# A change to a kernel

A Trainium2 kernel in raw Bass. Each change is traced through the code before it is run; then its result is given, and at the end why.

## The inputs

From the reference program:

~~~python
kernel_name = 'mk_cond_resid_d2_seqx_r4_aac9f7'
~~~

The reference program's inputs, by name, type and shape:

~~~text
x: float32 [8, 512, 256]
cond_256: float32 [8, 64]
L0_cond_Wqkv: float32 [768, 256]
L0_cond_bqkv: float32 [768]
L0_cond_Wout: float32 [256, 256]
L0_cond_bout: float32 [256]
L0_cond_Wc1: float32 [256, 320]
L0_cond_bc1: float32 [256]
L0_cond_Wc2: float32 [16, 256]
L0_cond_bc2: float32 [16]
L0_cond_We1: float32 [256, 64]
L0_cond_be1: float32 [256]
L0_cond_We2: float32 [256, 256]
L0_cond_be2: float32 [256]
L0_cond_ln_g: float32 [256]
L0_cond_ln_b: float32 [256]
L1_cond_rms_w: float32 [256]
L1_cond_wg_W: float32 [256, 8]
L1_cond_wg_b: float32 [8]
L1_cond_gg_W: float32 [64, 8]
L1_cond_gg_b: float32 [8]
L1_cond_W1: float32 [8, 256, 512]
L1_cond_b1: float32 [8, 512]
L1_cond_W2: float32 [8, 512, 512]
L1_cond_b2: float32 [8, 512]
L1_cond_W3: float32 [8, 512, 256]
L1_cond_b3: float32 [8, 256]
~~~

## The kernel

This version passes the check below. Parts that the changes do not touch are left out, as marked.

~~~python
import math
from contextlib import ExitStack
import numpy as np
import concourse.bass as bass
from concourse import mybir
P = 128
B, S, E = 8, 512, 256
H, HD = 16, 16
CD = 64
NX, M = 8, 512
T = B * S
ET = E // P
TT = S // P
G = 4
NG = H // G
HW = 32
SUM = HD
# ... lines 18 to 29 left out
TS = 256
TILES_MAX = 2 * T // TS + NX - 1
CAP = T + TS
ROW = E + 16
VW = E + HD
CW, DEST = E, E + NX
# ... lines 36 to 40 left out
WSCALE = 16.0
MT = M // P
SUB = TS // P
SNAPSHOT = B - 3
EARLY = (2 * (SNAPSHOT + 1) * S - NX * (TS - 1)) // TS + 1
# ... lines 46 to 48 left out
F16 = mybir.dt.float16
# ... lines 50 to 86 left out
def program(nc, dram, out):
    with ExitStack() as ctx:
        def sb(name, shape, dt=F32):
            return ctx.enter_context(nc.sbuf_tensor(name, shape, dt))
        banks = [ctx.enter_context(nc.psum_tensor(f"bank{i}", [P, 512], F32)) for i in range(8)]
        xs = nc.dram_tensor("xs", [NX * CAP + TS, ROW], F32).ap()
        parts_dram = nc.dram_tensor("parts_dram", [2, 2 * E, S], F16).ap()
        model(nc, ctx, dram, sb, banks, xs, parts_dram, out)
# ... lines 95 to 101 left out
def after(engine, semaphore, count):
    if not (isinstance(count, int) and count == 0):
        engine.wait_ge(semaphore, count)
# ... lines 105 to 121 left out
    15: [("c1", 1, 1)],
}
SETUP_PLAN = {-27: ["cond"], -18: ["wog"], -17: ["fp"], 1: ["fpT"], 2: ["gg"], 3: ["field"], 5: ["fa"]}
# ... lines 125 to 130 stand in the diff
TAIL = {0: [("ot", 3)], 1: [("at", 1)], 2: [("op", 0), ("op", 1)], 3: [("op", 2), ("op", 3)], 7: [("count", 0)]}
TABLE_AT = {(FINAL - 2, 0): 0, (FINAL - 2, 1): 1, (FINAL - 1, 0): 2, (FINAL - 1, 1): 3,
            (FINAL, 0): 4, (FINAL, 1): 5, (FINAL + 1, 0): 6}
RANK_AT = {FINAL + 6 + 2 * n: (1 + n // 2, n % 2) for n in range(2 * AHEAD - 1)}
SPLIT_AT = {FINAL + 4 + n: (n // 4, n % 4) for n in range(4 * AHEAD)}
# ... lines 136 to 164 left out
def model(nc, ctx, dram, sb, banks, xs, parts_dram, out):
    def sem(name):
        return ctx.enter_context(nc.semaphore(name))
    arena = sb("arena", [P, NX, 2, WEIGHTS], F16)
# ... lines 169 to 177 stand in the diff
    y = sb("y", [P, 2, SUB, E])
    tag = sb("tile_tag", [P, 2, SUB, ROW - E])
    y_dest = sb("y_dest", [P, 2, SUB], I32)
# ... lines 181 to 192 left out
    high, low, at = {}, {}, 0
    for n in SPLIT:
        width = VW if n == "wv" else E
        high[n], low[n] = (carve(raw_words.bitcast(F16), at + c * ET * width, [P, ET, width]) for c in range(2))
        at += 2 * ET * width
    lg = carve(raw_words, at // 2, [B, S])
    owned = [carve(raw_words, at // 2 + S, [P, EARLY, NX]), carve(raw_words, 0, [P, TILES_MAX + 2, 2 * NX])]
    product_of = [carve(raw_words, at // 2 + S + EARLY * NX, [P, EARLY, NX]),
                  carve(raw_words, 2 * NX * (TILES_MAX + 2), [P, TILES_MAX + 2, 2 * NX])]
    early = hh[0][:, :, :, :].rearrange("p r m n -> p (r m n)").bitcast(F32)
# ... lines 203 to 209 stand in the diff
    b3_words = b3[:, :, :].rearrange("p x e -> p (x e)")
    oT, vsum, bvx = carve(b3_words, 0, [P, S]), carve(b3_words, S, [P, E]), carve(b3_words, S + E, [P, VW])
    shift = carve(b3_words[:, S + E + VW:S + E + VW + S].bitcast(F16), 0, [G, 2, S])
# ... lines 213 to 218 left out
    w = {n: carve(region_, at, SHAPES[n]) for region_, at, n in (
        (pr_words, 0, "wq"), (pr_words, ET * E, "wk"), (hl_words[1], 0, "pe"), (x_words, 0, "bo"))}
    w.update(wo=wox[:, :, 0:E], bv=bvx[:, 0:E], b3=b3)
    for name, words, at in (("small", small, 0), ("cond", hl_words[0], 0), ("norm", hh_words, 0),
                            ("coh", pr_words, 2 * ET * E), ("field", pr_words, 4 * ET * E)):
# ... lines 224 to 234 left out
    ident = sb("ident16", [P, P], F16)
    ones16, tri16 = sb("ones16", [P, P], F16), sb("tri16", [P, P], F16)
    mx = sb("mx", [P, 2, TT, G])
# ... lines 238 to 244 stand in the diff
    squared_rows = sb("squared", [P, TT, E], BF16)
    squared = [squared_rows[:, t, :] for t in range(TT)]
    ssq, ms, rstd, power = (sb(n, [P, TT]) for n in ("ssq", "ms", "rstd", "power"))
    best_logit, total, inverse, first_key, second_key = (
        sb(n, [P, TT]) for n in ("best_logit", "total", "inverse", "first_key", "second_key"))
    top = sb("top", [P, 2, TT])
    hot = sb("hot", [P, 2, TT, NX])
    logit, gate, left, key, row, part = (sb(n, [P, TT, NX]) for n in ("logit", "gate", "left", "key", "row", "part"))
    both = sb("both", [P, TT, NX], F16)
    picked = sb("picked", [P, 2, TT, NX])
    NO = TILES_MAX + 2
# ... lines 256 to 261 left out
    tables = [{n: sb(f"{n}{c}", [P, size], I32) for n in ("expert", "rank", "row")} for c, size in enumerate((EARLY, NO))]
    def entry(name, i):
        late = not isinstance(i, int) or i >= EARLY
        return tables[late][name][0:1, bass.ds(i, 1)]
    x_in, xr_in = sem("x_in"), sem("xr_in")
    first_in, second_in, third_in, fourth_in = (sem(n + "_in") for n in ("first", "second", "third", "fourth"))
    w_high, w_low, wg_set, wgr_set, boc_set = sem("w_high"), sem("w_low"), sem("wg_set"), sem("wgr_set"), sem("boc_set")
    cleared, ones_set, bank_cleared = sem("cleared"), sem("ones_set"), sem("bank_cleared")
    max_set, field_exp, field_set = sem("max_set"), sem("field_exp"), sem("field_set")
    fp_set = sem("fp_set")
    x_hi, x_lo = sem("x_hi"), sem("x_lo")
    parts_high, parts_done = sem("parts_high"), sem("parts_done")
    parts_out, stack_in = sem("parts_out"), sem("stack_in")
    lower_out, lower_in = sem("lower_out"), sem("lower_in")
    a_ready, a_read, b_ready, b_read = sem("a_ready"), sem("a_read"), sem("b_ready"), sem("b_read")
    mx_split, shift_in = sem("mx_split"), sem("shift_in")
    slots_free, out_copied = sem("slots_free"), sem("out_copied")
    misc_ready, misc_read = [sem("ready0"), sem("ready1")], [sem("read0"), sem("read1")]
    z_ready, ez_ready, coh_set = sem("z_ready"), sem("ez_ready"), sem("coh_set")
    fv_set, faded, xr_ready = sem("fv_set"), sem("faded"), sem("xr_ready")
    gates_kept = sem("gates_kept")
    squares, logit_link, logits_set, gate_exp = sem("squares"), sem("logit_link"), sem("logits_set"), sem("gate_exp")
    best_set, hot_set, row_link, picked_set = sem("best_set"), sem("hot_set"), sem("row_link"), sem("picked_set")
    v_set, vhalf_set, vpart_set = sem("v_set"), sem("vhalf_set"), sem("vpart_set")
    marked, placed, scattered = sem("marked"), sem("placed"), sem("scattered")
    slot_set = sem("slot_set")
# ... lines 288 to 294 stand in the diff
    lo = [sem(f"lo{i}") for i in range(2)]
    y_made, y_done, y_out = sem("y_made"), sem("y_done"), [sem("y_out0"), sem("y_out1")]
    tag_in = [sem(f"tag_in{i}") for i in range(2)]
    b3_in = sem("b3_in")
# ... lines 299 to 305 stand in the diff
        for i in range(UNROLLED):
            body(i, i % 2, i // 2 + 1)
        engine.wait_ge(late_set, 1)
        with engine.Fori(0, (TILES_MAX - UNROLLED) // 2) as pair:
# ... lines 310 to 315 left out
    def lows_before(rank, half):
        return 4 * (rank - 1) + 2 * half + 2
    def evicted(engine, t):
        side, no = USES[t]
        engine.wait_ge(misc_read[side], no + 1)
    @block.sync
    def _(sp):
        def load(names, done):
            for n in names:
                sp.dma_start(w[n][tuple(slice(None) for _ in w[n].shape)], dram[n]).then_inc(done, 16)
        def load_x(b):
            sp.dma_start(xT[:, :, :], dram["xT"][:, :, b * S:(b + 1) * S]).then_inc(x_in, 16)
        def write_parts(n, b):
            i, done = PROJECTIONS[n], lower_out if b == 0 and n < 2 else parts_out
            sp.wait_ge(parts_done, 4 * b + n + 1)
            after(sp, stack_in, READS * b)
# ... lines 332 to 335 left out
        def read_first_stacks():
            for upper, written, done in ((0, lower_out, lower_in), (1, parts_out, stack_in)):
                pairs = slice(upper * PAIRS // 2, (upper + 1) * PAIRS // 2)
# ... lines 339 to 341 left out
        def read_stacks(b, j):
# ... lines 343 to 345 left out
            read_stack(b, j, slice(0, PAIRS), stack_in)
        def read_stack(b, j, pairs, done):
            for half in range(2):
                r = slice(half * ROW_HALF + j * HD, half * ROW_HALF + (j + 1) * HD)
                for stack, c, first in ((q, Q_PARTS[j], 0), (k, K_PARTS[j], E)):
                    here = parts_dram[c][first:first + E, :].rearrange("(i two d) n -> two d i n", two=2, d=HD)
                    sp.dma_start(stack[r, b % 2, pairs, :], here[half][:, pairs, :]).then_inc(done, 16)
        def store_shift(g, b):
            evicted(sp, ("mt", g, b))
            for half in range(2):
                r = half * ROW_HALF + STACK
                sp.dma_start(q[r:r + 1, b % 2, 2 * g:2 * g + 2, :], shift[2 * half:2 * half + 2, g % 2, :])\
                    .then_inc(shift_in, 16)
        def keep_rows(b):
            evicted(sp, ("op", 3, b))
            sp.dma_start(out[b * S:(b + 1) * S, :].rearrange("(t p) e -> p t e", p=P), rows[:, :, 0:E])\
                .then_inc(rows_kept, 16)
        def load_rank(rank, half):
            if rank > 0:
                sp.wait_ge(split_lo, lows_before(rank, half))
# ... lines 366 to 374 stand in the diff
        def fill(end):
            sp.dma_start(xs[bass.ds(end, S + TS), :].rearrange("(p r) n -> p r n", r=PADS), dram["pads"])\
                .then_inc(filled, 16)
# ... lines 378 to 384 left out
        for s in range(FIRST, LAST):
# ... lines 386 to 402 left out
            if s == -1:
                sp.dma_start(xs[NX * CAP:NX * CAP + TS, :].rearrange("(p r) n -> p r n", r=TS // P),
                             dram["pads"][:, 0:TS // P, :]).then_inc(filled, 16)
            if s == FINAL + 2:
                sp.wait_ge(early_set, 1)
                evicted(sp, ("c1", 1, B - 1))
                load_rank(0, 0)
                load_rank(0, 1)
            if s in RANK_AT:
# ... lines 412 to 438 stand in the diff
                sp.wait_ge(v_set, TT * B)
                sp.wait_ge(shift_in, 32 * B * NG)
                sp.dma_start(b3[:, :, :], dram["b3"]).then_inc(b3_in, 16)
            if r is not None and r + 1 < NX:
# ... lines 443 to 445 left out
            if now is not None and 4 <= now < 8:
                sp.wait_ge(ends_set, 1)
                for e in range(2 * (i - 4), 2 * (i - 3)):
                    fill(sp.value_load(iend[0:1, e:e + 1], min_val=0, max_val=NX * CAP - S - TS))
            if now == UNROLLED - 1:
                sp.wait_ge(scattered, 16 * 2 * TT * B)
        turns(sp, body)
        for par in range(2):
            sp.wait_ge(tag_in[par], 16 * ((TILES_MAX + 1 - par) // 2))
        sp.wait_ge(tile_in, 16 * (TILES_MAX + 2))
        sp.wait_ge(rows_kept, 16 * B)
        sp.wait_ge(filled, 16 * (NX + 1))
    @block.gpsimd
    def _(pool):
        def split_x(b):
            pool.wait_ge(x_hi, b + 1)
            nc.gpsimd.tensor_tensor(x_low[:, b % 2, :, :], xT[:, :, :], x_high[:, b % 2, :, :], ALU.subtract)\
                .then_inc(x_lo, 1)
        def split_projection(i, b):
            evicted(pool, ("pj", i, b))
            after(pool, parts_out, written_before(b))
# ... lines 467 to 470 left out
            nc.gpsimd.tensor_tensor(parts[:, 1, i, :], full[:, i, :], parts[:, 0, i, :], ALU.subtract)\
                .then_inc(parts_done, 1)
        def fade(i, b):
            evicted(pool, ("ot", 2 * i + 1, b))
            c = slice(i * E // 2, (i + 1) * E // 2)
            pool.wait_ge(fv_set, b + 1)
            nc.gpsimd.tensor_tensor(att[:, :, c], att[:, :, c], fv[:, :, c], ALU.add).then_inc(faded, 1)
        def field_values(b):
            evicted(pool, ("vs", 0, b))
            evicted(pool, ("fa", 0, 0))
            after(pool, faded, 2 * b)
            nc.gpsimd.tensor_tensor(fv[:, :, :], vsum[:, None, :].to_broadcast([P, TT, E]),
                                    fa[:, :, b:b + 1].to_broadcast([P, TT, E]), ALU.mult).then_inc(fv_set, 1)
        def bias_values(i, b):
            evicted(pool, ("v", i, b))
# ... lines 486 to 490 left out
        def sum_values(b):
            pool.wait_ge(v_set, TT * (b + 1))
            evicted(pool, ("gg", 0, 0))
# ... lines 494 to 498 left out
        def scale_logits(b):
# ... lines 500 to 505 left out
            nc.gpsimd.tensor_tensor(logit[:, :, :], rows[:, :, E:E + NX], rstd[:, :, None].to_broadcast([P, TT, NX]),
                                    ALU.mult).then_inc(logit_link, 1)
            pool.wait_ge(logit_link, n + 3)
            evicted(pool, ("gg", 0, 0))
            nc.gpsimd.tensor_tensor(logit[:, :, :], logit[:, :, :], gbias[:, b:b + 1, :].to_broadcast([P, TT, NX]),
                                    ALU.add).then_inc(logits_set, 1)
        def lower_logits(b):
            pool.wait_ge(best_set, b + 1)
            nc.gpsimd.tensor_tensor(logit[:, :, :], logit[:, :, :], best_logit[:, :, None].to_broadcast([P, TT, NX]),
                                    ALU.subtract).then_inc(logits_set, 1)
        def mark(b):
            pool.wait_ge(hot_set, b + 1)
            nc.gpsimd.tensor_tensor(both[:, :, :], hot[:, 0, :, :], hot[:, 1, :, :], ALU.add).then_inc(marked, 1)
        def weigh_rows(b):
            n = 2 * b
            pool.wait_ge(marked, b + 1)
            nc.gpsimd.tensor_tensor(part[:, :, :], gate[:, :, :], inverse[:, :, None].to_broadcast([P, TT, NX]), ALU.mult)\
                .then_inc(row_link, 1)
# ... lines 524 to 532 stand in the diff
            pool.wait_ge(v_set, TT * (b + 1))
            nc.gpsimd.tensor_copy(xr[:, :, E:E + NX], v[:, b % 2, :, H, 0:NX]).then_inc(gates_kept, 1)
        def add_out_bias(i):
            nc.gpsimd.tensor_tensor(xr[:, i, 0:E], xr[:, i, 0:E], w["bo"][:, :], ALU.add).then_inc(xr_ready, 1)
        def targets(b):
            pool.wait_ge(placed, b + 1)
# ... lines 539 to 549 stand in the diff
                nc.gpsimd.tensor_tensor(hl[which][:, par, m, :], hf[which][:, m, :], hh[which][:, par, m, :],
                                        ALU.subtract).then_inc(lo[which], 1)
                if which == 1 and m == MT - 2 and not (isinstance(i, int) and i == 0):
                    pool.wait_ge(y_done, i)
                    after(pool, y_out[par], (nth - 1) * 16 * SUB)
        def scatter_result(par):
            for s in range(SUB):
                pool.indirect_dma_start(out=out, out_offset=bass.IndirectOffsetOnAxis(ap=y_dest[:, par, s:s + 1], axis=0),
# ... lines 558 to 564 stand in the diff
        nc.gpsimd.memset(bvx[:, E + NX:VW], 0.0).then_inc(cleared, 1)
        nc.gpsimd.memset(high["wv"][:, :, E + NX:VW], 0.0).then_inc(cleared, 1)
        nc.gpsimd.memset(low["wv"][:, :, E + NX:VW], 0.0).then_inc(cleared, 1)
        pool.wait_ge(second_in, 16 * len(SECOND_LOADS))
        nc.gpsimd.tensor_copy(ident[:, :], w["ident"][:, :]).then_inc(cleared, 1)
        nc.gpsimd.tensor_scalar(region[:, :], w["count"][:, 0:NX], float(CAP), None, ALU.mult).then_inc(cleared, 1)
        nc.gpsimd.tensor_copy(tri16[:, :], w["tri"][:, :]).then_inc(cleared, 1)
        for s in range(FIRST, LAST):
            b, at = s // SLOTS, s % SLOTS
            if at == 1 and 0 <= b < B:
                evicted(pool, ("coh", 0, b))
                nc.gpsimd.tensor_scalar(z[:, :, :], z[:, :, :], -88.0, None, ALU.max).then_inc(z_ready, 1)
            if at == 2:
                if 0 <= b - 1 < B:
                    fade(1, b - 1)
                if 0 <= b < B:
                    pool.wait_ge(ez_ready, b + 1)
                    nc.gpsimd.tensor_scalar(coh[:, b % 2, :, :], ez[:, :, :], 1e-8 / KEEP, (1.0 + 1e-8) / KEEP,
                                            ALU.mult, ALU.add).then_inc(coh_set, 1)
# ... lines 584 to 653 left out
        pool.wait_ge(y_done, TILES_MAX)
        pool.wait_ge(y_out[TILES_MAX % 2], 16 * SUB * (TILES_MAX // 2))
        scatter_result((TILES_MAX - 1) % 2)
        for par in range(2):
            pool.wait_ge(y_out[par], 16 * SUB * ((TILES_MAX + 1 - par) // 2))
        pool.wait_ge(scattered, 16 * 2 * TT * B)
    @block.tensor
    def _(pe):
# ... lines 662 to 683 left out
        def pv(s):
# ... lines 685 to 688 left out
            if s % SLOTS == 0:
                pe.wait_ge(cleared, 11)
                pe.wait_ge(bank_cleared, 1)
                pe.wait_ge(v_set, TT * (s // SLOTS + 1))
            for h in range(G):
                last = nc.tensor.matmul(pv_bank[HW * h:HW * h + SUM + 1, :], v[:, par, jt, g * G + h, :], pr[:, jt, h, :],
                                        start=(jt == 0), stop=(jt == TT - 1), tile_position=(0, HW * h))
            last.then_inc(slots_free, 1)
        def inputs_ready(t):
# ... lines 698 to 700 left out
            if what == "v":
                pe.wait_ge(wg_set, 2)
                pe.wait_ge(cleared, 11)
# ... lines 704 to 728 left out
            elif what == "mt":
                pe.wait_ge(mx_split, b * NG + i + 1)
                pe.wait_ge(cleared, 11)
# ... lines 732 to 740 left out
            elif what == "count":
                pe.wait_ge(marked, b + 1)
                pe.wait_ge(cleared, 12)
# ... lines 744 to 749 left out
        def turned(m, src):
            for t in range(TT):
                last = nc.tensor.transpose(m[:, t * P:(t + 1) * P], src(t), w["ident"][:, :])
            return last
        def product(t):
# ... lines 755 to 759 left out
            if what in ("pj", "c1"):
                n = "wc1x" if what == "c1" else "wq" if i < ET else "wk"
                f = slice(i % ET * P, (i % ET + 1) * P)
                for e in range(ET):
                    last = thirds(m[:, :], high[n][:, e, f], low[n][:, e, f], x_high[:, b % 2, e, :], x_low[:, b % 2, e, :],
                                  e == 0, e == ET - 1, False)
            elif what == "v":
                r = slice(i * P, (i + 1) * P)
                for e in range(ET):
                    last = thirds(m[:, 0:VW], high["wv"][:, e, :], low["wv"][:, e, :], x_high[:, b % 2, e, r],
                                  x_low[:, b % 2, e, r], e == 0, e == ET - 1, True)
            elif what == "cond":
                for f in range(ET):
                    nc.tensor.matmul(m[:, f * B:(f + 1) * B], w["we1"][:, f * P:(f + 1) * P], w["cT"][:, :],
                                     start=(f == 0), stop=True, skip_group_check=True)
                    last = nc.tensor.matmul(m[:, (ET + f) * B:(ET + f + 1) * B], w["wc1c"][:, f * P:(f + 1) * P],
                                            w["cT"][:, :], start=False, stop=True, skip_group_check=True)
            elif what == "wog":
# ... lines 778 to 781 left out
                for e in range(ET):
                    last = nc.tensor.matmul(m[:, ET * NX:(ET + 1) * NX], bocr[:, e, :], wgr[:, e, :],
                                            start=False, stop=(e == ET - 1), skip_group_check=True)
            elif what == "gg":
                for c in range(B):
                    last = nc.tensor.matmul(m[:, c * NX:(c + 1) * NX], crep[:, c, :], w["gg"][:, :],
                                            start=(c == 0), stop=True, skip_group_check=True)
            elif what == "fp":
                for e in range(ET):
                    last = nc.tensor.matmul(m[0:B, 0:E], e1[:, e, :], w["we2"][:, e, :], start=(e == 0), stop=(e == ET - 1))
            elif what == "fpT":
                for e in range(ET):
                    last = nc.tensor.transpose(m[:, e * B:(e + 1) * B], fp[:, e * P:(e + 1) * P], w["ident"][0:B, 0:B])
            elif what == "field":
                for e in range(ET):
                    last = nc.tensor.matmul(m[0:B, :], fpT[:, e, :], w["pe"][:, e, :], start=(e == 0), stop=(e == ET - 1))
            elif what == "fa":
                for t2 in range(TT):
                    last = nc.tensor.transpose(m[:, t2 * B:(t2 + 1) * B], lg[:, t2 * P:(t2 + 1) * P], w["ident"][0:B, 0:B])
            elif what == "coh":
                for t2 in range(TT):
                    for e in range(ET):
                        last = nc.tensor.matmul(m[:, t2 * H:(t2 + 1) * H], hT[:, e, t2 * P:(t2 + 1) * P],
                                                w["wc2"][:, e, :], start=(t2 == 0 and e == 0), stop=(e == ET - 1),
                                                skip_group_check=True)
            elif what == "vs":
                last = nc.tensor.matmul(m[:, 0:E], ones[:, :], vpart[:, :], start=True, stop=True)
            elif what == "mt":
                turned_shift = m[0:G, 0:S // 2].bitcast(F16)
                for t2 in range(TT):
                    last = nc.tensor.transpose(turned_shift[:, t2 * P:(t2 + 1) * P], mxp[:, i % 2, t2, :], ident[:, :])
            elif what == "ot":
                last = turned(m, lambda t2: oT[:, t2 * P:(t2 + 1) * P])
            elif what == "at":
                last = turned(m, lambda t2: att[:, t2, i * P:(i + 1) * P])
            elif what == "op":
                for e in range(ET):
                    last = nc.tensor.matmul(m[:, 0:E + NX], attT[:, e, i * P:(i + 1) * P], wox[:, e, :],
                                            start=(e == 0), stop=(e == ET - 1))
            elif what == "count":
                marks = both[:, :, :].rearrange("p t e -> p (t e)")
                nc.tensor.matmul(m[:, 0:TT * NX], tri16[:, :], marks, start=True, stop=True, skip_group_check=True)
                for t2 in range(1, TT + 1):
# ... lines 825 to 838 stand in the diff
            return arena[:, bass.ds(e, 1), part, at:at + cols.stop - cols.start].rearrange("p a n -> p (a n)")
# ... lines 840 to 846 stand in the diff
                if m % 2 == 0 and not (isinstance(i, int) and i == 0):
                    pe.wait_ge(full_set[which], (i - 1) * MT + m + 2)
                out = layer[which][m // 2][:, m % 2 * TS:(m % 2 + 1) * TS]
                c = slice(m * P, (m + 1) * P)
                for k in range(K):
                    if which == 1 and m == 0:
                        pe.wait_ge(lo[0], i * MT + k + 1)
                    ah, al = (xh[:, k, :], xl[:, k, :]) if which == 0 else (hh[0][:, par, k, :], hl[0][:, par, k, :])
                    for n, (a, part) in enumerate(((ah, 0), (ah, 1), (al, 0))):
                        last = nc.tensor.matmul(out, weights(name, part, e, k, c), a,
                                                start=(k == 0 and n == 0),
                                                stop=(k == K - 1 and n == 2), skip_group_check=True)
                last.then_inc(made[which], 1)
        def final(i, par, e):
            after(pe, y_made, i)
            for s in range(SUB):
                r = slice(s * P, (s + 1) * P)
                for k in range(MT):
                    if s == 0:
                        pe.wait_ge(lo[1], i * MT + k + 1)
                    ah, al = hh[1][:, par, k, r], hl[1][:, par, k, r]
                    for n, (a, part) in enumerate(((ah, 0), (ah, 1), (al, 0))):
                        last = nc.tensor.matmul(y_bank[:, s * E:(s + 1) * E], a,
                                                weights("w3", part, e, k, slice(0, E)),
                                                start=(k == 0 and n == 0),
                                                stop=(k == MT - 1 and n == 2), skip_group_check=True)
            last.then_inc(made[2], 1)
        def rank_of(i):
            return pe.value_load(entry("rank", i), min_val=0, max_val=NX - 1)
# ... lines 876 to 881 left out
        for s in range(FIRST, LAST):
            scores(s, (0, 1))
            if scored(s - 1):
                pv(s - 1)
            for t in shift_task(s):
                product(t)
# ... lines 888 to 900 stand in the diff
            next_rank = rank_of(i + 1)
# ... lines 902 to 908 stand in the diff
            hidden(1, i, par, rank_of(i))
            if now == 1:
                pe.wait_ge(out_copied, B * NG)
            if now != 0:
                final(i - 1, 1 - par, rank_of(i - 1))
# ... lines 914 to 917 left out
        final(TILES_MAX - 1, (TILES_MAX - 1) % 2, rank_of(TILES_MAX - 1))
    @block.scalar
    def _(act):
# ... lines 921 to 924 left out
        def split_weights(n):
            act.wait_ge(*((first_in, 16 * len(FIRST_LOADS)) if n in FIRST_LOADS else (third_in, 16 * len(THIRD_LOADS))))
            nc.scalar.activation(high[n][:, :, 0:E], w[n][:, :, :], ACT.Copy, scale=PSCALE).then_inc(w_high, 1)
        def split_x(b):
# ... lines 929 to 932 left out
            nc.scalar.activation(x_high[:, b % 2, :, :], xT[:, :, :], ACT.Copy).then_inc(x_hi, 1)
        def take(t):
            what, i, b = t
            if what == "pj":
# ... lines 937 to 939 left out
                after(act, parts_done, 4 * b)
# ... lines 941 to 946 left out
            elif what == "v":
# ... lines 948 to 951 left out
                nc.scalar.activation(v[:, b % 2, i, :, 0:HD], m[:, 0:VW].rearrange("p (h d) -> p h d", d=HD), ACT.Copy,
                                     scale=1.0 / PSCALE).then_inc(done, 1)
            elif what == "at":
                m, done = ready(t)
                nc.scalar.activation(attT[:, i, :], m[:, :], ACT.Copy).then_inc(done, 1)
            elif what == "cond":
# ... lines 958 to 960 left out
                for f in range(ET):
                    last = nc.scalar.activation(cbias[:, f, :], m[:, (ET + f) * B:(ET + f + 1) * B], ACT.Identity,
                                                bias=w["bc1"][:, f:f + 1])
                last.then_inc(done, 1)
# ... lines 965 to 968 left out
        def copy_out(s):
# ... lines 970 to 974 left out
            nc.scalar.activation(oT[:, :], pv_bank[:, :], ACT.Copy).then_inc(out_copied, 1)
        def exps(s, ns):
            for n in ns:
                no = s * G + n
                if n == 0:
                    after(act, slots_free, max(s - TT + 1, 0))
                act.wait_ge(b_ready, no + 1)
                nc.scalar.activation(pr[:, s % TT, n, :], b_bank[no % B_RING][:, :], ACT.Exp, scale=SCALE).then_inc(b_read, 1)
        def square_rows(t, b):
            evicted(act, ("op", t, b))
            nc.scalar.activation(squared[t], rows[:, t, 0:E], ACT.Square, accum_out=ssq[:, t:t + 1]).then_inc(squares, 1)
# ... lines 986 to 988 left out
        def split_quarter(rank, c):
# ... lines 990 to 992 left out
                act.wait_ge(x_lo, B)
            elif (rank, c) == (7, 0):
                act.wait_ge(faded, 2 * B)
# ... lines 996 to 1005 stand in the diff
                act.wait_ge(made[which], i * MT + m // 2 * 2 + 2)
                if not (isinstance(i, int) and i < 1):
                    act.wait_ge(lo[which], (i - 1) * MT + m + 1)
                nc.scalar.activation(hf[which][:, m, :], layer[which][m // 2][:, m % 2 * TS:(m % 2 + 1) * TS],
                                     ACT.Relu, bias=bias[which][:, bass.ds(e, 1), m], scale=1.0 / WSCALE)\
                    .then_inc(full_set[which], 1)
                if splits is not None and m % 2 == 1:
                    split_quarter(splits, m // 2 + 2 * which)
        def load(names, done):
            for n in names:
                act.dma_start(w[n][tuple(slice(None) for _ in w[n].shape)], dram[n]).then_inc(done, 16)
# ... lines 1017 to 1021 left out
        for s in range(FIRST, LAST):
# ... lines 1023 to 1025 left out
                split_weights("wv")
            if scored(s):
                exps(s, (0, 1))
            if at % TT == 0 and scored(s - 1):
# ... lines 1030 to 1036 stand in the diff
            for t in tasks(s):
                take(t)
            if at == 1 and 0 <= b < B:
                act.wait_ge(z_ready, b + 1)
# ... lines 1041 to 1064 stand in the diff
        turns(act, body)
    @block.vector
    def _(dve):
        V = nc.vector
# ... lines 1069 to 1088 left out
        def take(t):
# ... lines 1090 to 1106 left out
            elif what == "fp":
# ... lines 1108 to 1111 left out
                chain(V.tensor_scalar(fp[:, :], fp[:, :], st[:, 1:2], None, ALU.subtract))
# ... lines 1113 to 1129 left out
            elif what == "coh":
                after(dve, ez_ready, b)
                V.tensor_tensor(z[:, :, :], m[:, 0:TT * H].rearrange("p (t h) -> p t h", t=TT),
                                w["bc2"][:, None, :].to_broadcast([P, TT, H]), ALU.add).then_inc(done, 1)
            elif what == "vs":
                after(dve, fv_set, b)
                V.tensor_copy(vsum[:, :], m[:, 0:E]).then_inc(done, 1)
            elif what == "mt":
                if b * NG + i >= 2:
                    dve.wait_ge(shift_in, 32 * (b * NG + i - 1))
                V.tensor_copy(shift[:, i % 2, :], m[0:G, 0:S // 2].bitcast(F16)).then_inc(done, 1)
            elif what == "op":
# ... lines 1142 to 1148 stand in the diff
                                      m[:, 0:TT * NX].rearrange("p (t e) -> p t e", t=TT), ALU.add))
                V.tensor_tensor(start[:, :], start[:, :], m[:, TT * NX:(TT + 1) * NX], ALU.add).then_inc(done, 1)
                dve.wait_ge(done, no + 1)
                if b == B - 2:
                    V.tensor_copy(iend[:, :], start[:, :]).then_inc(ends_set, 1)
            elif what == "ot":
                dve.wait_ge(coh_set, b + 1)
# ... lines 1156 to 1165 left out
        def route_batch(step, b):
# ... lines 1167 to 1169 left out
            elif step == 1:
                dve.wait_ge(gate_exp, b + 1)
                if b > 0:
                    dve.wait_ge(row_link, 2 * b)
# ... lines 1174 to 1207 left out
        def early_table(step):
# ... lines 1209 to 1237 left out
            elif step == 6:
# ... lines 1239 to 1241 left out
                V.scalar_tensor_tensor(tables[0]["row"][:, :], w["count"][:, 0:n], float(TS), number[:, 0:n],
                                       ALU.mult, ALU.subtract).then_inc(early_set, 1)
        def late_table(step):
            n, here = NO, slice(NX, 2 * NX)
            if step == 0:
                chain(V.tensor_tensor(counted[:, :], start[:, :], region[:, :], ALU.subtract))
                chain(V.scalar_tensor_tensor(counted[:, :], fulls[:, :], -float(TS), counted[:, :], ALU.mult, ALU.add))
                chain(V.tensor_scalar(icount[:, :], counted[:, :], float(TS - 1), None, ALU.add))
                chain(V.tensor_scalar(icount[:, :], icount[:, :], TS.bit_length() - 1, None, ALU.arith_shift_right))
                chain(V.tensor_copy(rest[:, :], icount[:, :]))
            elif step == 1:
                running(ends[:, here], rest)
                chain(V.tensor_scalar(ends[:, here], ends[:, here], ends[:, NX - 1:NX], None, ALU.add))
                chain(V.tensor_tensor(moved[:, here], ends[:, here], rest[:, :], ALU.subtract))
                chain(V.tensor_tensor(moved[:, here], moved[:, here], fulls[:, :], ALU.subtract))
                chain(V.scalar_tensor_tensor(moved[:, here], moved[:, here], float(TS), region[:, :], ALU.mult, ALU.subtract))
# ... lines 1258 to 1265 left out
            elif step == 4:
                look_up(number[:, :], moved, n, 2 * NX)
                chain(V.tensor_scalar(used[:, :], w["count"][:, :], ends[:, 2 * NX - 1:2 * NX], None, ALU.is_lt))
                chain(V.scalar_tensor_tensor(number[:, :], w["count"][:, :], float(TS), number[:, :], ALU.mult, ALU.subtract))
                chain(V.scalar_tensor_tensor(number[:, :], number[:, :], float(-NX * CAP), used[:, :], ALU.add, ALU.mult))
                V.tensor_scalar(tables[1]["row"][:, :], number[:, :], float(NX * CAP), None, ALU.add).then_inc(late_set, 1)
        def split_weights(n):
# ... lines 1273 to 1282 stand in the diff
                if m == 0 and not (isinstance(i, int) and i < 2):
                    dve.wait_ge(made[which + 1], (i - 1) * (MT if which == 0 else 1))
                nc.vector.tensor_copy(hh[which][:, par, m, :], hf[which][:, m, :]).then_inc(hi[which], 1)
                if splits is not None and m % 2 == 1:
                    split_quarter(splits, m // 2 + 2 * which)
        def take_final(i, par, nth):
            e = dve.value_load(entry("expert", i), min_val=0, max_val=NX - 1)
            dve.wait_ge(made[2], i + 1)
            after(dve, y_out[par], (nth - 1) * 16 * SUB)
            for s in range(SUB):
                last = nc.vector.scalar_tensor_tensor(y[:, par, s, :], y_bank[:, s * E:(s + 1) * E], 1.0 / WSCALE,
                                                      w["b3"][:, bass.ds(e, 1), :].rearrange("p a n -> p (a n)"),
                                                      ALU.mult, ALU.add)
            last.then_inc(y_made, 1)
            dve.wait_ge(tag_in[par], 16 * nth)
            dve.wait_ge(y_made, i + 1)
            for s in range(SUB):
                nc.vector.tensor_scalar(y[:, par, s, :], y[:, par, s, :], tag[:, par, s, bass.ds(e, 1)], None, ALU.mult)
            nc.vector.tensor_copy(y_dest[:, par, :], tag[:, par, :, DEST - E]).then_inc(y_done, 1)
        def split_quarter(rank, c):
# ... lines 1303 to 1307 left out
            elif (rank, c) == (2, 0):
                dve.wait_ge(b_ready, FINAL * G)
# ... lines 1310 to 1318 left out
            V.scalar_tensor_tensor(lo_part, raw_quarter(c), WSCALE, hi_part, ALU.mult, ALU.subtract).then_inc(split_lo, 1)
        def set_units(half):
            r = slice(half * ROW_HALF + HW, (half + 1) * ROW_HALF)
# ... lines 1322 to 1325 left out
        V.tensor_tensor(x_low[:, 0, :, :], xT[:, :, :], x_high[:, 0, :, :], ALU.subtract).then_inc(x_lo, 1)
# ... lines 1327 to 1336 left out
        V.scalar_tensor_tensor(low["wv"][:, :, E:E + NX], wgr[:, :, :], PSCALE, high["wv"][:, :, E:E + NX],
                               ALU.mult, ALU.subtract).then_inc(wg_set, 1)
        set_units(1)
        dve.wait_ge(cleared, 11)
        chain(V.tensor_copy(start[:, :], region[:, :]))
        for s in range(FIRST, LAST):
# ... lines 1343 to 1356 left out
                early_table(TABLE_AT[s, 0])
            if scored(s + LEAD):
                reduce_head(s + LEAD, 2)
# ... lines 1360 to 1383 stand in the diff
                route_batch(1, B - 1)
                route_batch(2, B - 1)
            elif now == 8:
# ... lines 1387 to 1397 left out
            else:
                take_final(i - 1, 1 - par, nth if par else nth - 1)
            if now == 3:
                take(("op", 2, B - 1))
                take(("op", 3, B - 1))
# ... lines 1403 to 1408 stand in the diff
                late_table(1)
            elif now == 9:
                late_table(3)
        turns(dve, body)
        take_final(TILES_MAX - 1, (TILES_MAX - 1) % 2, (TILES_MAX - 1) // 2 + 1)
# ... lines 1414 to 1431 left out
def arranged(i):
    def cols(a):
        return np.asarray(a).reshape(-1, P).T
    def rows(a):
# ... lines 1436 to 1443 left out
    dest = np.arange(T, dtype=np.float32).reshape(-1, P).T
    pads = np.zeros((P * PADS, ROW), np.float32)
    pads[:, DEST] = T + np.arange(P * PADS) % TS
# ... lines 1447 to 1450 left out
    return {
        "xT": rows(x.T), "x": x.reshape(T // P, P, E).transpose(1, 0, 2),
# ... lines 1453 to 1476 left out
~~~

## The check

Each version is built for the chip and then run in the instruction-level simulator with its race detector on. The run must end, and the outputs must be finite and agree with the reference within bounds. A version can fail by a data race, a semaphore race, a deadlock, NaN or inf, wrong values, a read of memory that it has not written, or a refusal by the build. The simulator fills memory that was never written with NaN and refuses most reads of bytes that still belong to an earlier tile.

## Change 1, to the kernel above

~~~diff
--- before.py
+++ after.py
@@ -125,6 +125,7 @@
 ROUTE_AT = {(9, 0): 0, (10, 1): 1, (11, 0): 2, (11, 1): 3, (12, 0): 4, (13, 1): 5}
 SLOTS = NG * TT
 BIAS_AT = {14: 14, 15: 15, 0: 16, 1: 17}
+SENT_AT = {8: 0, 10: 1}
 LEAD = 6
 FIRST, LAST = -28, B * SLOTS
 FINAL = (B - 1) * SLOTS
@@ -169,9 +170,7 @@
     def room(first, last):
         return arena[:, first:last, :, :].rearrange("p r c n -> p (r c n)")
     raw = sb("raw", [P, 2, HALF])
-    x_tile = sb("x_tile", [P, SUB, E])
-    x_parts = sb("x_parts", [P, 2, ET, TS], F16)
-    xh, xl = x_parts[:, 0, :, :], x_parts[:, 1, :, :]
+    x_parts = [sb(f"x_parts{i}", [P, 2, ET, TS], F16) for i in range(2)]
     hf = [sb(f"hf{i}", [P, MT, TS]) for i in range(2)]
     hh = [sb(f"hh{i}", [P, 2, MT, TS], F16) for i in range(2)]
     hl = [sb(f"hl{i}", [P, 2, MT, TS], F16) for i in range(2)]
@@ -203,7 +202,7 @@
     crep = early[0:CD, :].rearrange("c (b p) -> c b p", p=P)
     vhalf = early[:, 0:2 * E].rearrange("p (t h d) -> p t h d", t=2, d=HD)
     vpart = early[:, 2 * E:3 * E]
-    x_words = x_parts[:, :, :, :].rearrange("p c e n -> p (c e n)").bitcast(F32)
+    x_words = x_parts[0][:, :, :, :].rearrange("p c e n -> p (c e n)").bitcast(F32)
     ones, z, ez = carve(x_words, E, [P, P]), carve(x_words, E + P, [P, TT, H]), carve(x_words, E + P + TT * H, [P, TT, H])
     y_words = y[:, :, :, :].rearrange("p r s e -> p (r s e)")
     fp, sq = carve(y_words, 0, [B, E]), carve(y_words, E, [B, E])
@@ -238,7 +237,8 @@
     mxp = sb("mxp", [P, 2, TT, G], F16)
     coh = sb("coh", [P, 2, TT, H])
     div, rdiv = sb("div", [P, TT, G]), sb("rdiv", [P, TT, G])
-    rows = sb("rows", [P, TT, ROW])
+    rows, sent = sb("rows", [P, TT, E + NX]), sb("sent", [P, TT, ROW])
+    sent_parts = sent[:, :, 0:E].bitcast(F16).rearrange("p t (c e) -> p t c e", c=2)
     slot, place = sb("slot", [P, 2, TT], I32), sb("place", [P, 2, TT])
     start, region = sb("start", [P, NX]), sb("region", [P, NX])
     iend = sb("iend", [P, NX], I32)
@@ -288,7 +288,7 @@
     rows_kept, ends_set, filled = sem("rows_kept"), sem("ends_set"), sem("filled")
     link = sem("link")
     raw_in = [sem("raw_half0"), sem("raw_half1")]
-    tile_in, tile_turned, tile_hi, tile_lo = sem("tile_in"), sem("tile_turned"), sem("tile_hi"), sem("tile_lo")
+    tile_in, sent_high, sent_low = sem("tile_in"), sem("sent_high"), sem("sent_low")
     made = [sem(f"layer{i}") for i in range(3)]
     full_set = [sem(f"full{i}") for i in range(2)]
     hi = [sem(f"hi{i}") for i in range(2)]
@@ -299,7 +299,7 @@
     split_hi, split_lo = sem("split_hi"), sem("split_lo")
     early_set, late_set = sem("early_set"), sem("late_set")
     a_bank, b_bank, pv_bank, misc = banks[0:3], banks[3:5], banks[5], banks[6:8]
-    layer, t_bank, y_bank = [banks[1:3], banks[3:5]], banks[0], banks[5]
+    layer, y_bank = [banks[1:3], banks[3:5]], banks[5]
     bias = [w["b1"], w["b2"]]
     block = ctx.enter_context(nc.Block())
     def turns(engine, body):
@@ -366,9 +366,10 @@
             e = sp.value_load(order[0:1, rank:rank + 1], min_val=0, max_val=NX - 1)
             here = dram["we"][:, bass.ds(e, 1), half * HALF:(half + 1) * HALF].rearrange("p a n -> p (a n)")
             sp.dma_start(raw[:, half, :], here).then_inc(raw_in[half], 16)
-        def load_tile(i):
+        def load_tile(i, par):
             row = sp.value_load(entry("row", i), min_val=0, max_val=NX * CAP)
-            sp.dma_start(x_tile[:, :, :], xs[bass.ds(row, TS), 0:E].rearrange("(s p) e -> p s e", p=P)).then_inc(tile_in, 16)
+            sp.dma_start(x_parts[1 - par][:, :, :, :].rearrange("p c e n -> p (c e) n"),
+                         xs.bitcast(F16)[bass.ds(row, TS), 0:2 * E], transpose=True).then_inc(tile_in, 16)
         def load_tag(i, par):
             row = sp.value_load(entry("row", i), min_val=0, max_val=NX * CAP)
             sp.dma_start(tag[:, par, :, :], xs[bass.ds(row, TS), E:ROW].rearrange("(s p) n -> p s n", p=P)).then_inc(tag_in[par], 16)
@@ -412,27 +413,23 @@
                 load_rank(*RANK_AT[s])
             if s == FINAL + 9:
                 sp.wait_ge(scattered, 16 * 2 * TT * (SNAPSHOT + 1))
-                load_tile(0)
+                load_tile(0, 0)
                 load_tag(0, 0)
             if s == FINAL + 13:
-                sp.wait_ge(tile_turned, 1)
-                load_tile(1)
+                sp.wait_ge(xr_ready, TT * B)
+                sp.wait_ge(fv_set, B)
+                sp.wait_ge(coh_set, B)
+                load_tile(1, 1)
         load_rank(AHEAD, 1)
-        sp.wait_ge(tile_turned, 2)
-        load_tile(2)
         def body(i, par, nth):
             now, r = i if isinstance(i, int) else None, split_rank(i)
-            if now is None:
-                sp.wait_ge(tile_turned, i + 2)
-                load_tile(i + 2)
+            sp.wait_ge(made[0], (i + 1) * MT)
+            load_tile(i + 2, par)
             if now != 0:
                 after(sp, y_done, i - 1)
                 load_tag(i, par)
             if r is not None and r + 1 < NX:
                 load_rank(r + 1, 0)
-            if now is not None and now + 3 < EARLY:
-                sp.wait_ge(tile_turned, i + 3)
-                load_tile(i + 3)
             if now == 0:
                 evicted(sp, ("ot", 3, B - 1))
                 sp.wait_ge(fv_set, B)
@@ -524,9 +521,10 @@
             evicted(pool, ("count", 0, b))
             nc.gpsimd.tensor_tensor(picked[:, :, :, :], hot[:, :, :, :], row[:, None, :, :].to_broadcast([P, 2, TT, NX]),
                                     ALU.mult).then_inc(picked_set, 1)
-            nc.gpsimd.tensor_copy(rows[:, :, DEST], w["dest"][:, b * TT:(b + 1) * TT])
+            after(pool, scattered, 16 * 2 * TT * b)
+            nc.gpsimd.tensor_copy(sent[:, :, DEST], w["dest"][:, b * TT:(b + 1) * TT])
             pool.wait_ge(row_link, n + 1)
-            nc.gpsimd.tensor_tensor(rows[:, :, CW:CW + NX], both[:, :, :], part[:, :, :], ALU.mult).then_inc(row_link, 1)
+            nc.gpsimd.tensor_tensor(sent[:, :, CW:CW + NX], both[:, :, :], part[:, :, :], ALU.mult).then_inc(row_link, 1)
         def keep_gate_inputs(b):
             pool.wait_ge(xr_in, 16 * (b + 1))
             pool.wait_ge(third_in, 16 * len(THIRD_LOADS))
@@ -539,11 +537,12 @@
             nc.gpsimd.tensor_copy(slot[:, :, :], place[:, :, :]).then_inc(slot_set, 1)
             pool.wait_ge(slot_set, b + 1)
             pool.wait_ge(row_link, 2 * b + 2)
+            pool.wait_ge(sent_low, 2 * (b + 1))
         def scatter(first, last):
             for n in range(first, last):
                 i, t = divmod(n, TT)
                 pool.indirect_dma_start(out=xs, out_offset=bass.IndirectOffsetOnAxis(ap=slot[:, i, t:t + 1], axis=0),
-                                        in_=rows[:, t, :], in_offset=None).then_inc(scattered, 16)
+                                        in_=sent[:, t, :], in_offset=None).then_inc(scattered, 16)
         def take_hidden(which, i, par, nth=None):
             for m in range(MT):
                 pool.wait_ge(hi[which], i * MT + m + 1)
@@ -558,7 +557,7 @@
                                         in_=y[:, par, s, :], in_offset=None, compute_op=ALU.add).then_inc(y_out[par], 16)
         nc.gpsimd.memset(ones[:, :], 1.0).then_inc(cleared, 1)
         nc.gpsimd.memset(v[:, :, :, 0:H, SUM:SUM + 1], 1.0).then_inc(cleared, 1)
-        nc.gpsimd.memset(rows[:, :, :], 0.0).then_inc(cleared, 1)
+        nc.gpsimd.memset(sent[:, :, :], 0.0).then_inc(cleared, 1)
         nc.gpsimd.memset(ssq[:, :], 0.0).then_inc(cleared, 1)
         nc.gpsimd.memset(ones16[:, :], 1.0).then_inc(cleared, 1)
         nc.gpsimd.memset(power[:, :], -0.5).then_inc(cleared, 1)
@@ -825,14 +824,6 @@
                     last = nc.tensor.matmul(m[:, t2 * NX:(TT + 1) * NX], ones16[:, :], marks[:, 0:(TT + 1 - t2) * NX],
                                             start=False, stop=(t2 == TT), skip_group_check=True)
             last.then_inc(misc_ready[side], 1)
-        def turn(i):
-            pe.wait_ge(tile_in, (i + 1) * 16)
-            after(pe, tile_lo, i)
-            for e in range(ET):
-                for s in range(SUB):
-                    last = nc.tensor.transpose(t_bank[:, (e * SUB + s) * P:(e * SUB + s + 1) * P],
-                                               x_tile[:, s, e * P:(e + 1) * P], w["ident"][:, :])
-            last.then_inc(tile_turned, 1)
         def weights(name, part, e, k, cols):
             first, width = LAYERS[name]
             at = first + k * width + cols.start
@@ -840,7 +831,8 @@
         def hidden(which, i, par, e):
             name, K = ("w1", ET) if which == 0 else ("w2", MT)
             if which == 0:
-                pe.wait_ge(tile_lo, i + 1)
+                pe.wait_ge(tile_in, (i + 1) * 16)
+                xh, xl = (x_parts[1 - par][:, c, :, :] for c in range(2))
                 if isinstance(i, int) and i == 0:
                     pe.wait_ge(split_lo, 4)
             for m in range(MT):
@@ -888,13 +880,9 @@
             scores(s, (2, 3))
             for t in tasks(s):
                 product(t)
-            if s == FINAL + 12:
+            if s == FINAL + 14:
                 pe.wait_ge(a_read, B * SLOTS * G)
-                turn(0)
-            elif s == FINAL + 14:
                 hidden(0, 0, 0, rank_of(0))
-            elif s == FINAL + 15:
-                turn(1)
         pv(LAST - 1)
         def body(i, par, nth):
             now = i if isinstance(i, int) else None
@@ -902,7 +890,6 @@
             if now is not None and i + 1 < NX:
                 pe.wait_ge(split_lo, 4 * (i + 2))
             hidden(0, i + 1, 1 - par, next_rank)
-            turn(i + 2)
             if now in (0, 3):
                 for t in tail_tasks(now):
                     product(t)
@@ -996,10 +983,10 @@
                 evicted(act, ("op", 3, B - 1))
             nc.scalar.activation(arena[:, rank, 0, c * QUARTER:(c + 1) * QUARTER], raw_quarter(c), ACT.Copy, scale=WSCALE)\
                 .then_inc(split_hi, 1)
-        def take_turned(i):
-            act.wait_ge(tile_turned, i + 1)
-            after(act, made[0], i * MT)
-            nc.scalar.activation(xh[:, :, :].rearrange("p e n -> p (e n)"), t_bank[:, :], ACT.Copy).then_inc(tile_hi, 1)
+        def send_high(b):
+            evicted(act, ("op", TT - 1, b))
+            after(act, scattered, 16 * 2 * TT * b)
+            nc.scalar.activation(sent_parts[:, :, 0, :], rows[:, :, 0:E], ACT.Copy).then_inc(sent_high, 1)
         def take_hidden(which, i, par, splits=None):
             e = act.value_load(entry("expert", i), min_val=0, max_val=NX - 1)
             for m in range(MT):
@@ -1030,7 +1017,9 @@
                 copy_out(s - 1)
             if 4 <= at < 8 and 0 <= b - 1 < B:
                 square_rows(at - 4, b - 1)
-            if at == 10 and 0 <= b - 1 < B:
+            if at == 8 and 0 <= b - 1 < B:
+                send_high(b - 1)
+            elif at == 10 and 0 <= b - 1 < B:
                 weigh(b - 1)
             if scored(s):
                 exps(s, (2, 3))
@@ -1041,24 +1030,21 @@
                 nc.scalar.activation(ez[:, :, :], z[:, :, :], ACT.Exp, scale=-1.0).then_inc(ez_ready, 1)
             if at == 4 and 0 < b + 2 < B:
                 split_x(b + 2)
-            if s == FINAL + 13:
-                act.wait_ge(xr_ready, TT * B)
-                take_turned(0)
-            elif s == FINAL + 15:
+            if s == FINAL + 15:
                 take_hidden(0, 0, 0)
             if s in SPLIT_AT:
                 split_quarter(*SPLIT_AT[s])
         copy_out(LAST - 1)
-        take_turned(1)
         def body(i, par, nth):
             r, now = split_rank(i), i if isinstance(i, int) else None
             take_hidden(0, i + 1, 1 - par, r)
-            take_turned(i + 2)
             if now == 2:
                 take(("at", 1, B - 1))
             if now == 4:
                 for t in range(TT):
                     square_rows(t, B - 1)
+            elif now == 5:
+                send_high(B - 1)
             elif now == 6:
                 weigh(B - 1)
             take_hidden(1, i, par, r)
@@ -1142,7 +1128,6 @@
                 dve.wait_ge(gates_kept, b + 1)
                 dve.wait_ge(xr_ready, TT * b + i + 1)
                 after(dve, rows_kept, 16 * b)
-                after(dve, scattered, 16 * 2 * TT * b)
                 V.tensor_tensor(rows[:, i, 0:E + NX], m[:, 0:E + NX], xr[:, i, :], ALU.add).then_inc(done, 1)
             elif what == "count":
                 chain(V.tensor_tensor(row[:, :, :], start[:, None, :].to_broadcast([P, TT, NX]),
@@ -1273,10 +1258,10 @@
             dve.wait_ge(w_high, SPLIT.index(n) + 1)
             V.scalar_tensor_tensor(low[n][:, :, 0:E], w[n][:, :, :], PSCALE, high[n][:, :, 0:E], ALU.mult, ALU.subtract)\
                 .then_inc(w_low, 1)
-        def take_turned(i):
-            dve.wait_ge(tile_hi, i + 1)
-            nc.vector.tensor_tensor(xl[:, :, :].rearrange("p e n -> p (e n)"), t_bank[:, :],
-                                    xh[:, :, :].rearrange("p e n -> p (e n)"), ALU.subtract).then_inc(tile_lo, 1)
+        def send_low(half, b):
+            r = slice(half * TT // 2, (half + 1) * TT // 2)
+            dve.wait_ge(sent_high, b + 1)
+            V.tensor_tensor(sent_parts[:, r, 1, :], rows[:, r, 0:E], sent_parts[:, r, 0, :], ALU.subtract).then_inc(sent_low, 1)
         def take_hidden(which, i, par, splits=None):
             for m in range(MT):
                 dve.wait_ge(full_set[which], i * MT + m + 1)
@@ -1360,24 +1345,22 @@
                 reduce_head(s + LEAD, 3)
             for t in tasks(s):
                 take(t)
+            if at in SENT_AT and 0 <= b - 1 < B:
+                send_low(SENT_AT[at], b - 1)
             if (at, 1) in ROUTE_AT and 0 <= b - 1 < B:
                 route_batch(ROUTE_AT[at, 1], b - 1)
             if (s, 1) in TABLE_AT:
                 early_table(TABLE_AT[s, 1])
-            if s == FINAL + 13:
-                take_turned(0)
-            elif s == FINAL + 15:
+            if s == FINAL + 15:
                 take_hidden(0, 0, 0)
             if s in SPLIT_AT:
                 split_quarter(*SPLIT_AT[s])
-        take_turned(1)
         def body(i, par, nth):
             r, now = split_rank(i), i if isinstance(i, int) else None
             if now == 3:
                 take(("op", 0, B - 1))
                 take(("op", 1, B - 1))
             take_hidden(0, i + 1, 1 - par, r)
-            take_turned(i + 2)
             if now == 5:
                 route_batch(0, B - 1)
             elif now == 6:
@@ -1403,6 +1386,9 @@
             elif now == 6:
                 route_batch(3, B - 1)
                 route_batch(4, B - 1)
+            elif now == 5:
+                send_low(0, B - 1)
+                send_low(1, B - 1)
             elif now == 7:
                 take(("count", 0, B - 1))
             elif now == 8:
~~~

### Trace

1. The diff, in order.
 - Constants: SENT_AT is added. x_tile and the single x_parts become x_parts[0..1], and x_words now aliases x_parts[0].
 - rows narrows to E+NX = 264 columns. sent [P, 4, 272] and its fp16 view sent_parts are new.
 - Semaphores tile_turned, tile_hi and tile_lo go; sent_high and sent_low come. t_bank (bank 0) goes.
 - SP: load_tile becomes a transposing DMA into x_parts[1-par], and its waits change.
 - Pool: weigh_rows, targets, scatter and the memset use sent.
 - PE: turn goes, and hidden waits on tile_in. The a_read wait moves to FINAL+14.
 - ACT and DVE: take_turned is replaced by send_high and send_low. DVE's "op" loses its scattered wait.

2. Space and parity. x_tile was 2·256·4 = 2048 B, and the second x_parts is 2·2·256·2 = 2048 B. rows falls from 4352 to 4224 B and sent adds 4352 B, so growth is 4224 B per partition. The total cannot be formed from the printed lines. One semaphore fewer is used. load_tile(0, 0) fills x_parts[1], and hidden(0, 0, 0) reads x_parts[1]. load_tile(1, 1) fills x_parts[0], and hidden(0, 1, 1) reads x_parts[0]. Tile i+2 has tile i's parity. These match.

3. Layout. sent[:, :, 0:E] as fp16 is 512 words, high then low. xs as fp16 has 544 words a row, and the load takes [256, 512] of them. Transposed, word c·256 + e·128 + p goes to partition p, block (c e), which is what xh and xl need. fp16, an SBUF destination, issue from SP and a partition count that is a multiple of 16 meet the Trainium skill's DMA page on transposes. Only SP transposes, so there is no second transposing stream. Pads are zeros in columns 0:E, so both halves are zero.

4. Who writes sent before the scatter? Columns 0:256 come from send_high and send_low, 256:264 and 264 from Pool, and 265:272 from the memset. targets waits `sent_low, 2 * (b + 1)`. Each send_low waits `sent_high, b + 1`, so the high half is covered through it. Overwriting sent for batch b needs scattered 128·b on ACT and Pool, and DVE inherits that through sent_high. This closes.

5. May rows be overwritten early without the scattered wait? The scatter no longer reads rows. rows_kept 16·b covers the output DMA. ACT's squares and send_high precede sent_high, which DVE awaited in send_low(b-1) before op(0, b). Pool's logits read reaches DVE through gate_exp. This closes too.

6. Tail: ACT runs send_high(B-1) in body 5 before its second hidden layer. DVE runs send_low twice in body 5, after op 2 and op 3 in body 3. Pool's targets come after placed. No circular wait shows.

7. x_parts[0] holds bo, ones, z and ez until load_tile(1, 1). SP waits xr_ready TT·B (bo), fv_set B (after vs, so ones) and coh_set B (ez, and through it z). All readers are covered. coh_set B comes at FINAL+2, so this does not hang on printed lines.

8. Trips of load_tile. EARLY = (6144 - 2040)//256 + 1 = 17. The old loads ran 0, 1, 2, then i+3 up to 16, then i+2 in the loop, which fits UNROLLED = 15. The new i+2 gives 16 at body 14 and 17 at body 15, after the scattered wait. The last is 40, for 41 loads, matching `16 * (TILES_MAX + 2)`. The overwrite guard `made[0], (i + 1) * MT` means hidden(0, i) is finished, and that is the previous reader of the same buffer. WAR closes.

9. Does tile_in still identify one load? The old load_tile(1) stood behind `tile_turned, 1`, which PE raised after `tile_in, 16`. Every later load likewise waited for the turn of the tile before, so one load was in flight at a time. In the new code SP issues load_tile(0, 0) at FINAL+9 and load_tile(1, 1) at FINAL+13. The waits before the second are xr_ready, fv_set and coh_set, and none follows tile 0's completion. PE's wait `tile_in, (i + 1) * 16` at FINAL+14 asks for 16 on the semaphore that both DMAs raise. The count alone does not tell tile 0's increments from tile 1's.

10. Is this only a start-up matter? In body 0, SP waits made[0] ≥ 4, which proves tile 0 landed, then issues load_tile(2, 0). Nothing says tile 1 landed. PE then waits tile_in ≥ 32 for tile 1, and tile 2's increments can fill that count. In a middle trip, i = 20, made[0] ≥ 84 proves tile 20 was used, tile 22 is issued, and tile 21 may be in flight while PE waits for 16·22. The same holds at the last trips. The pattern is structural.

11. Could sharing the SP queue order the two? The Trainium skill's DMA page says completion is not FIFO per issuing engine, that up to 16 engines finish independently, and that two in-flight DMAs sharing one semaphore let a count pass before the first has landed. The kernel elsewhere gives tag_in, raw_in and y_out one semaphore per buffer. tile_in has one semaphore over two buffers, so nothing closes the question.

12. Neighbouring counts. shift_in also waits on partial totals; whether its waits order each store is partly in left-out lines, and the change does not touch it. The bank use is sound: layer 0 uses banks 1 and 2 after a_read B·SLOTS·G on PE.

13. Ranking: the tile_in wait can be met by increments of different loads, and that in every trip. Its consequence would be a stale x_parts read, but the ambiguous wait itself is what a detector meets first. Remaining doubts are the SBUF total, the builder's acceptance of the transposed shape with a dynamic row, and aliases in left-out lines. The forecast is a semaphore race on tile_in.

Verdict before the run: it fails with a semaphore race (chance of passing: 21 in 100).

### Result

The version failed with a semaphore race.

~~~text
SemaphoreRace: SP (I-663) increments semaphore 166:tile_in from 32 to 48 and is not ordered after PE (I-7473)'s wait for it >= 32, which can be met by SP (I-616) (incremented it to 32) and also by this update: on hardware the wait may pass after either.
~~~

## Trying a fix

Steps 9 and 10 found this. Load I-616 raised `tile_in` to 32; load I-663, tile 2 in body 0, takes it to 48. PE's wait I-7473 for 32 wants tile 1, whose landing `made[0]` does not prove. Each buffer needs its own semaphore and per-buffer counts.

~~~diff
--- before.py
+++ after.py
@@ -289,5 +289,5 @@
     link = sem("link")
     raw_in = [sem("raw_half0"), sem("raw_half1")]
-    tile_in, sent_high, sent_low = sem("tile_in"), sem("sent_high"), sem("sent_low")
+    tile_in, sent_high, sent_low = [sem(f"tile_in{i}") for i in range(2)], sem("sent_high"), sem("sent_low")
     made = [sem(f"layer{i}") for i in range(3)]
     full_set = [sem(f"full{i}") for i in range(2)]
@@ -370,5 +370,5 @@
             row = sp.value_load(entry("row", i), min_val=0, max_val=NX * CAP)
             sp.dma_start(x_parts[1 - par][:, :, :, :].rearrange("p c e n -> p (c e) n"),
-                         xs.bitcast(F16)[bass.ds(row, TS), 0:2 * E], transpose=True).then_inc(tile_in, 16)
+                         xs.bitcast(F16)[bass.ds(row, TS), 0:2 * E], transpose=True).then_inc(tile_in[par], 16)
         def load_tag(i, par):
             row = sp.value_load(entry("row", i), min_val=0, max_val=NX * CAP)
@@ -450,5 +450,6 @@
         for par in range(2):
             sp.wait_ge(tag_in[par], 16 * ((TILES_MAX + 1 - par) // 2))
-        sp.wait_ge(tile_in, 16 * (TILES_MAX + 2))
+        for par in range(2):
+            sp.wait_ge(tile_in[par], 16 * ((TILES_MAX + 3 - par) // 2))
         sp.wait_ge(rows_kept, 16 * B)
         sp.wait_ge(filled, 16 * (NX + 1))
@@ -829,8 +830,8 @@
             at = first + k * width + cols.start
             return arena[:, bass.ds(e, 1), part, at:at + cols.stop - cols.start].rearrange("p a n -> p (a n)")
-        def hidden(which, i, par, e):
+        def hidden(which, i, par, e, nth=None):
             name, K = ("w1", ET) if which == 0 else ("w2", MT)
             if which == 0:
-                pe.wait_ge(tile_in, (i + 1) * 16)
+                pe.wait_ge(tile_in[par], 16 * nth)
                 xh, xl = (x_parts[1 - par][:, c, :, :] for c in range(2))
                 if isinstance(i, int) and i == 0:
@@ -883,5 +884,5 @@
             if s == FINAL + 14:
                 pe.wait_ge(a_read, B * SLOTS * G)
-                hidden(0, 0, 0, rank_of(0))
+                hidden(0, 0, 0, rank_of(0), 1)
         pv(LAST - 1)
         def body(i, par, nth):
@@ -890,5 +891,5 @@
             if now is not None and i + 1 < NX:
                 pe.wait_ge(split_lo, 4 * (i + 2))
-            hidden(0, i + 1, 1 - par, next_rank)
+            hidden(0, i + 1, 1 - par, next_rank, nth + par)
             if now in (0, 3):
                 for t in tail_tasks(now):
~~~

Load i+2 shares a semaphore only with load i and starts after `made[0]` shows PE used tile i, so its increments follow PE's wait. Tile i+1 is load number `nth + par` of its buffer; the 41 loads end as 21 and 20. One semaphore is added, restoring the count before the change. The risk is a later fault hidden by this one, in the `sent` handover or the numerical result. Chance of passing: 77 in 100.

The patched version passed the check.

The pass confirms the cause: with one semaphore per buffer, the reported race is gone. The patch cures it for every pair of neighbouring loads, since two such loads go to different buffers, and it gives up none of the planned overlap; its cost is one semaphore. Load i+2 shares its semaphore with every load of its parity, not only with load i, but all of those have landed by the time PE has used tile i. Another place is SP: a wait for each load's completion before the next load would also do, but would end the overlap of the loads with each other. The patched version was not run on a chip.

## Why change 1 failed

The Trainium skill's DMA page gives the deciding rule: when two DMAs in flight share a semaphore, a count can be reached before the earlier one has landed. Before the change, each load after the first stood behind `tile_turned` for the previous tile, which kept one load in flight. On a chip, PE could multiply a partly stale `x_parts[0]`.

The trace in hindsight. The forecast was right, by the true cause; steps 9 and 10 decided it. The reported wait is for 32, so it is tile 1's. The wait for 16 was not reported. The pass settles the SBUF total, the builder's acceptance of the transposed load and, in the simulator, the rest of the `sent` path. Steps 8 (`UNROLLED`) and 12 (`shift_in`) lean partly on left-out lines; the patched version leaves `shift_in` as it was.

To carry over. When a change prefetches a DMA into a second buffer and replaces the wait that kept one load in flight, check whether the next load's increments are ordered after the consumer's wait for the current load, or after the current load's own increments; if they are ordered after neither, one shared completion count cannot tell the loads apart.
